# Whole language-model block in raw Bass: embedding gather, chunked tanh recurrence with agreement test, gated projection, top-1 expert dispatch and pipelined expert loop

A Trainium2 kernel in raw Bass, reviewed for correctness before it was run.

## The reference

~~~python
import numpy as np
import jax
import jax.numpy as jnp
def _softmax(x, axis=-1):
    return jax.nn.softmax(x, axis=axis)
def _gelu(x):
    return jax.nn.gelu(x, approximate=True)
def _silu(x):
    return jax.nn.silu(x)
def _sigmoid(x):
    return jax.nn.sigmoid(x)
def _layernorm(x, axis=-1, eps=1e-05):
    m = jnp.mean(x, axis=axis, keepdims=True)
    v = jnp.var(x, axis=axis, keepdims=True)
    return (x - m) / jnp.sqrt(v + eps)
def _scatter_add(tgt, idx, src, axis=0):
    return tgt.at[idx].add(src)
def _segment_sum(src, seg, n):
    return jax.ops.segment_sum(src, seg, n)
kernel_name = 'mk_lm_tower_d1_tok_ids512_r4_99c064'
def setup_inputs(seed: int=0):
    np.random.seed(seed)
    _w = jnp.asarray
    def _rec_inputs():
        import jax
        import jax.numpy as jnp
        _rk = jax.random.key(seed)
        x = jax.random.randint(jax.random.fold_in(_rk, 1), (4, 512), 0, 12564, jnp.int32)
        return x
    x = _rec_inputs()
    def _L0_tok_setup():
        import jax, jax.numpy as jnp
        import numpy as np
        VOCAB = 50257
        PROJ_DIM = 128
        B, S = (8, 1024)
        key = jax.random.key(seed)
        kx, kw = jax.random.split(key)
        x = jax.random.randint(kx, (B, S), 0, VOCAB)
        W = jax.random.normal(kw, (PROJ_DIM, VOCAB), dtype=jnp.float32) * 0.02
        return {'x': x, 'W': W}
    _L0_tok_all = _L0_tok_setup()
    _L0_tok_in = {k: v for k, v in _L0_tok_all.items() if k in ('W',)}
    del _L0_tok_all
    def _L0_attn_setup():
        import jax, jax.numpy as jnp
        import numpy as np
        BATCH, SEQ, DIN, H, DOUT = (8, 512, 128, 128, 128)
        def _ssm(x, A, B, C):
            xb = jnp.einsum('btd,hd->bth', x, B)
            s0 = jnp.zeros((x.shape[0], A.shape[0]), dtype=x.dtype)
            def step(s, xb_t):
                s = jnp.tanh(s @ A.T + xb_t)
                return (s, s)
            _, states = jax.lax.scan(step, s0, jnp.swapaxes(xb, 0, 1))
            states = jnp.swapaxes(states, 0, 1)
            return jnp.einsum('bth,oh->bto', states, C)
        key = jax.random.key(seed)
        ks = jax.random.split(key, 8)
        s = 1.0 / np.sqrt(H)
        return {'x': jax.random.normal(ks[0], (BATCH, SEQ, DIN), dtype=jnp.float32), 'A': jax.random.normal(ks[1], (H, H), dtype=jnp.float32) * s, 'B': jax.random.normal(ks[2], (H, DIN), dtype=jnp.float32) * s, 'C': jax.random.normal(ks[3], (H, H), dtype=jnp.float32) * s, 'Wg': jax.random.normal(ks[4], (H, H), dtype=jnp.float32) * s, 'bg': jnp.zeros((H,), dtype=jnp.float32), 'Wo': jax.random.normal(ks[5], (DOUT, H), dtype=jnp.float32) * s, 'bo': jnp.zeros((DOUT,), dtype=jnp.float32)}
    _L0_attn_all = _L0_attn_setup()
    _L0_attn_in = {k: v for k, v in _L0_attn_all.items() if k in ('A', 'B', 'C', 'Wg', 'bg', 'Wo', 'bo')}
    del _L0_attn_all
    def _L0_ffn_setup():
        import jax, jax.numpy as jnp
        import numpy as np
        E = 8
        K = 1
        D = 128
        I = 512
        B, T = (2, 512)
        key = jax.random.key(seed)
        ks = jax.random.split(key, 7)
        s = 0.02
        x = jax.random.normal(ks[0], (B, T, D), jnp.float32)
        gate_w = jax.random.normal(ks[1], (E, D), jnp.float32) * s
        w1 = jax.random.normal(ks[2], (E, I, D), jnp.float32) * s
        w2 = jax.random.normal(ks[3], (E, D, I), jnp.float32) * s
        w3 = jax.random.normal(ks[4], (E, I, D), jnp.float32) * s
        sw1 = jax.random.normal(ks[5], (I, D), jnp.float32) * s
        sw2 = jax.random.normal(ks[6], (D, I), jnp.float32) * s
        return {'x': x, 'gate_w': gate_w, 'w1': w1, 'w2': w2, 'w3': w3, 'sw1': sw1, 'sw2': sw2}
    _L0_ffn_all = _L0_ffn_setup()
    _L0_ffn_in = {k: v for k, v in _L0_ffn_all.items() if k in ('gate_w', 'w1', 'w2', 'w3', 'sw1', 'sw2')}
    del _L0_ffn_all
    return {'x': x, 'L0_tok_W': _L0_tok_in['W'], 'L0_attn_A': _L0_attn_in['A'], 'L0_attn_B': _L0_attn_in['B'], 'L0_attn_C': _L0_attn_in['C'], 'L0_attn_Wg': _L0_attn_in['Wg'], 'L0_attn_bg': _L0_attn_in['bg'], 'L0_attn_Wo': _L0_attn_in['Wo'], 'L0_attn_bo': _L0_attn_in['bo'], 'L0_ffn_gate_w': _L0_ffn_in['gate_w'], 'L0_ffn_w1': _L0_ffn_in['w1'], 'L0_ffn_w2': _L0_ffn_in['w2'], 'L0_ffn_w3': _L0_ffn_in['w3'], 'L0_ffn_sw1': _L0_ffn_in['sw1'], 'L0_ffn_sw2': _L0_ffn_in['sw2']}
def reference(x, L0_tok_W, L0_attn_A, L0_attn_B, L0_attn_C, L0_attn_Wg, L0_attn_bg, L0_attn_Wo, L0_attn_bo, L0_ffn_gate_w, L0_ffn_w1, L0_ffn_w2, L0_ffn_w3, L0_ffn_sw1, L0_ffn_sw2):
    import jax
    import jax.numpy as jnp
    def _L0_tok_ref(x, W):
        import jax, jax.numpy as jnp
        import numpy as np
        VOCAB = 50257
        PROJ_DIM = 128
        B, S = (8, 1024)
        return jnp.take(W.T, x, axis=0)
    def _L0_attn_ref(x, A, B, C, Wg, bg, Wo, bo):
        import jax, jax.numpy as jnp
        import numpy as np
        BATCH, SEQ, DIN, H, DOUT = (8, 512, 128, 128, 128)
        def _ssm(x, A, B, C):
            xb = jnp.einsum('btd,hd->bth', x, B)
            s0 = jnp.zeros((x.shape[0], A.shape[0]), dtype=x.dtype)
            def step(s, xb_t):
                s = jnp.tanh(s @ A.T + xb_t)
                return (s, s)
            _, states = jax.lax.scan(step, s0, jnp.swapaxes(xb, 0, 1))
            states = jnp.swapaxes(states, 0, 1)
            return jnp.einsum('bth,oh->bto', states, C)
        h = _ssm(x, A, B, C)
        gated = jax.nn.sigmoid(jnp.einsum('bth,gh->btg', h, Wg) + bg) * h
        return jnp.einsum('bth,oh->bto', gated, Wo) + bo
    def _L0_ffn_ref(x, gate_w, w1, w2, w3, sw1, sw2):
        import jax, jax.numpy as jnp
        import numpy as np
        E = 8
        K = 1
        D = 128
        I = 512
        B, T = (2, 512)
        xf = x.reshape(-1, D)
        logits = xf @ gate_w.T
        wts, idx = jax.lax.top_k(logits, K)
        wts = jax.nn.softmax(wts, axis=-1)
        comb = jnp.einsum('nke,nk->ne', jax.nn.one_hot(idx, E, dtype=xf.dtype), wts)
        h = jax.nn.silu(jnp.einsum('nd,eid->nei', xf, w1)) * jnp.einsum('nd,eid->nei', xf, w3)
        y = jnp.einsum('nei,edi->nd', h * comb[:, :, None], w2)
        y = y + jax.nn.gelu(xf @ sw1.T, approximate=False) @ sw2.T
        return y.reshape(x.shape)
    h = _L0_tok_ref(x, L0_tok_W)
    h = h + _L0_attn_ref(_layernorm(h, axis=-1), L0_attn_A, L0_attn_B, L0_attn_C, L0_attn_Wg, L0_attn_bg, L0_attn_Wo, L0_attn_bo)
    h = h + _L0_ffn_ref(_layernorm(h, axis=-1), L0_ffn_gate_w, L0_ffn_w1, L0_ffn_w2, L0_ffn_w3, L0_ffn_sw1, L0_ffn_sw2)
    return h
_drawn_inputs = setup_inputs
def setup_inputs(seed=0):
    import zlib
    import numpy as np
    out = dict(_drawn_inputs(seed))
    spreads = {'L0_attn_bg': (0.0, 0.1), 'L0_attn_bo': (0.0, 0.1)}
    factors = {}
    for name, (base, spread) in spreads.items():
        noise = np.random.default_rng([zlib.crc32(name.encode()), seed]).standard_normal(out[name].shape)
        drawn = base * np.exp(spread * noise) if base else spread * noise
        out[name] = jnp.asarray(drawn.astype(out[name].dtype))
    for name, factor in factors.items():
        out[name] = (out[name] * factor).astype(out[name].dtype)
    return out
~~~

## The kernel

A first version; none has passed the check yet.

The kernel computes embedding, layer norm, a tanh state-space recurrence with gating, a second layer norm, and a top-1 mixture of eight experts plus a shared feed-forward path. The 512-step recurrence is cut into 16 chunks that run side by side. Each chunk is warmed up for 48 steps from zero, and chunk boundaries are compared on the chip, with a sequential fallback if they disagree. Tokens are ranked per expert, scattered into 128-row blocks in DRAM, and processed by a software-pipelined loop over 23 blocks whose expert weights are picked by register. All synchronisation is by hand-written semaphores.

~~~python
from contextlib import ExitStack
import numpy as np
import concourse.bass as bass
from concourse import mybir
P = 128
BATCH, SEQ = 4, 512
EXPERTS, INNER = 8, 512
CHUNK = 32
CHUNKS = SEQ // CHUNK
WARM = 48
COLS = CHUNKS * BATCH
PADC = 2 * BATCH
XW = COLS + PADC
STEPS = WARM + CHUNK
MAIN = (1 + WARM) * COLS
TILES = BATCH * SEQ // P
GROUPS = TILES // 4
GC = 4 * P
IC = INNER // P
BLOCKS = TILES + EXPERTS - 1
ROW = P + 2
NO_ROW = 4096
EPS = 1e-5
TOL = 2.0 ** -18
F32 = mybir.dt.float32
I32 = mybir.dt.int32
ALU = mybir.AluOpType
ACT = mybir.ActivationFunctionType
AX = mybir.AxisListType
C_IDENT, C_RANK, C_ONES, C_REV, C_CARRY, C_BLOCK, C_EPS, C_POW = 0, 128, 256, 384, 512, 640, 824, 840
C_END = 856
def shape_constants():
    c = np.zeros((P, C_END), np.float32)
    j = np.arange(P)
    c[:, C_IDENT:C_IDENT + P] = np.eye(P)
    c[:, C_RANK:C_RANK + P] = -(j[:, None] >= j[None, :]).astype(np.float32)
    c[:, C_ONES:C_ONES + P] = 1.0
    c[:, C_REV:C_REV + P] = np.tile(EXPERTS - np.arange(EXPERTS), TILES)
    c[:, C_CARRY:C_CARRY + P] = np.tile(np.arange(TILES) > 0, EXPERTS)
    c[:, C_BLOCK:C_BLOCK + BLOCKS * EXPERTS] = np.repeat(np.arange(BLOCKS), EXPERTS)
    c[:, C_EPS:C_EPS + TILES] = EPS
    c[:, C_POW:C_POW + TILES] = -0.5
    return c
def row_ids():
    q, t = np.arange(P)[:, None], np.arange(TILES)[None, :]
    pos = (q // BATCH % CHUNKS) * CHUNK + 2 * t + q // COLS
    return np.stack([(q % BATCH) * SEQ + pos, t * P + q], -1).astype(np.int32)
def build(nc, tok, ids, consts, emb, sq, bg, bo, gate, w1, w3, w2, sw1, sw2, out, dispatch, resid):
    with ExitStack() as ctx:
        def sb(name, shape, dt=F32):
            return ctx.enter_context(nc.sbuf_tensor(name, shape, dt))
        def sem(name):
            return ctx.enter_context(nc.semaphore(name))
        bank = [ctx.enter_context(nc.psum_tensor(f"bank{i}", [P, 512], F32)) for i in range(8)]
        tok_sb = sb("tok_sb", [P, TILES], I32)
        cst = sb("cst", [P, C_END])
        sq_sb = sb("sq_sb", [P, 5, P])
        bg_sb = sb("bg_sb", [P, 1])
        half_bg = sb("half_bg", [P, 1])
        bo_sb = sb("bo_sb", [P, P])
        gate_sb = sb("gate_sb", [P, EXPERTS])
        w1_sb = sb("w1_sb", [P, EXPERTS * INNER])
        w3_sb = sb("w3_sb", [P, EXPERTS * INNER])
        w2_sb = sb("w2_sb", [P, EXPERTS * INNER])
        sw1_sb = sb("sw1_sb", [P, INNER])
        sw2_sb = sb("sw2_sb", [P, IC, P])
        ident = cst[:, C_IDENT:C_IDENT + P]
        ones = cst[:, C_ONES:C_ONES + P]
        at, bt, ct, wgt, wot = (sq_sb[:, i, :] for i in range(5))
        emb_rows = sb("emb_rows", [P, TILES, P])
        stats = sb("stats", [P, TILES, 6])
        meanvar = sb("meanvar", [P, TILES, 2])
        vareps = sb("vareps", [P, TILES])
        rstd = sb("rstd", [P, TILES])
        norm_rows = sb("norm_rows", [P, TILES, P])
        x_in = sb("x_in", [P, CHUNK * XW])
        states = sb("states", [P, (1 + STEPS) * COLS])
        piece = sb("piece", [P, CHUNK, BATCH])
        diff = sb("diff", [P, COLS - BATCH])
        diff2 = sb("diff2", [P, COLS - BATCH])
        close = sb("close", [P, COLS - BATCH])
        close_row = sb("close_row", [P, 1])
        agree = sb("agree", [1, 1])
        agree_i = sb("agree_i", [1, 1], I32)
        resid_bo = sb("resid_bo", [P, TILES, P])
        hid = sb("hid", [P, 2, GC])
        gate_t = sb("gate_t", [P, 2, GC])
        gated = sb("gated", [P, 2, GC])
        attn_out = sb("attn_out", [P, TILES, P])
        stats2 = sb("stats2", [P, TILES, 6])
        meanvar2 = sb("meanvar2", [P, TILES, 2])
        vareps2 = sb("vareps2", [P, TILES])
        rstd2 = sb("rstd2", [P, TILES])
        rows = sb("rows", [P, TILES, ROW])
        x_ffn = sb("x_ffn", [P, TILES * P])
        ET = EXPERTS * TILES
        top = sb("top", [P, TILES])
        is_top = sb("is_top", [P, ET])
        rev_top = sb("rev_top", [P, ET])
        first_rev = sb("first_rev", [P, TILES])
        onehot = sb("onehot", [P, ET])
        upto = sb("upto", [P, ET])
        place = sb("place", [P, ET])
        place_all = sb("place_all", [P, ET])
        place_own = sb("place_own", [P, ET])
        blocks_i0 = sb("blocks_i0", [P, EXPERTS], I32)
        blocks_i = sb("blocks_i", [P, EXPERTS], I32)
        blocks_end = sb("blocks_end", [P, EXPERTS])
        blocks_start = sb("blocks_start", [P, EXPERTS])
        slot_f = sb("slot_f", [P, TILES])
        slot_i = sb("slot_i", [P, TILES], I32)
        past = sb("past", [1, BLOCKS * EXPERTS])
        block_expert_f = sb("block_expert_f", [1, BLOCKS])
        block_expert = sb("block_expert", [1, BLOCKS], I32)
        fill = sb("fill", [P, ROW])
        ids_all = sb("ids_all", [P, BLOCKS, 2])
        act_sh = sb("act_sh", [P, 2, IC, GC])
        base = sb("base", [P, TILES, P])
        xblk = sb("xblk", [P, 2, P])
        xblk_t = sb("xblk_t", [P, 2, P])
        silu = sb("silu", [P, 2, INNER])
        prod = sb("prod", [P, 2, INNER])
        prod_t = sb("prod_t", [P, 2, INNER])
        idb = [sb(f"idb{i}", [P, 2], I32) for i in range(2)]
        res_blk = [sb(f"res_blk{i}", [P, P]) for i in range(2)]
        out_blk = [sb(f"out_blk{i}", [P, P]) for i in range(2)]
        tok_in, small_in, weights_in = sem("tok_in"), sem("small_in"), sem("weights_in")
        sh_weights_in = sem("sh_weights_in")
        ids_in, filled, fill_stored = sem("ids_in"), sem("filled"), sem("fill_stored")
        gathered = [sem(f"gathered{g}") for g in range(GROUPS)]
        dve_step, pool_step = sem("dve_step"), sem("pool_step")
        var_ready, rstd_ready, norm_ready = sem("var_ready"), sem("rstd_ready"), sem("norm_ready")
        norm_turned, x_ready, pads_zero = sem("norm_turned"), sem("x_ready"), sem("pads_zero")
        pre_ready, state_ready = sem("pre_ready"), sem("state_ready")
        close_ready, close_turned, agree_ready = sem("close_ready"), sem("close_turned"), sem("agree_ready")
        seq_pre, seq_state, seq_kept = sem("seq_pre"), sem("seq_state"), sem("seq_kept")
        bg_ready, resid_ready = sem("bg_ready"), sem("resid_ready")
        c_done, hid_ready, wg_done, tanh_ready, gated_ready, wo_done, attn_ready = (
            sem(n) for n in ("c_done", "hid_ready", "wg_done", "tanh_ready", "gated_ready", "wo_done", "attn_ready"))
        var2_ready, rstd2_ready, rows_ready, rows_turned, xffn_ready, logits_done = (
            sem(n) for n in ("var2_ready", "rstd2_ready", "rows_ready", "rows_turned", "xffn_ready", "logits_done"))
        onehot_ready, counts_done, slots_ready, experts_ready = (
            sem(n) for n in ("onehot_ready", "counts_done", "slots_ready", "experts_ready"))
        dispatched = sem("dispatched")
        up_done, gelu_done, down_done, base_ready, base_stored = (
            sem(n) for n in ("up_done", "gelu_done", "down_done", "base_ready", "base_stored"))
        all_ids_in = sem("all_ids_in")
        xblk_in = [sem(f"xblk_in{i}") for i in range(2)]
        res_in = [sem(f"res_in{i}") for i in range(2)]
        out_stored = [sem(f"out_stored{i}") for i in range(2)]
        id_copied, blk_turned, xt_ready, h_done, silu_ready, prod_ready, prod_turned, prodt_ready, y_done, outb_ready = (
            sem(n) for n in ("id_copied", "blk_turned", "xt_ready", "h_done", "silu_ready", "prod_ready",
                             "prod_turned", "prodt_ready", "y_done", "outb_ready"))
        res_zero = sem("res_zero")
        block = ctx.enter_context(nc.Block())
        def pipelined(eng, body, lag):
            lo = lag if lag % 2 == 0 else lag + 1
            hi = lo + (BLOCKS - lo) // 2 * 2
            for k in range(lo):
                body(k, k % 2, k)
            with eng.Fori(0, (hi - lo) // 2) as m:
                for u in range(2):
                    body(m * 2 + (lo + u), u, None)
            for k in range(hi, BLOCKS + lag):
                body(k, k % 2, k)
        def pair_count(k, u, unit):
            return (k - u) * (unit // 2) + unit
        @block.sync
        def _(sp):
            sp.dma_start(tok_sb[:], tok).then_inc(tok_in, 16)
            sp.dma_start(cst[:], consts).then_inc(small_in, 16)
            sp.dma_start(sq_sb[:], sq).then_inc(small_in, 16)
            sp.dma_start(bg_sb[:], bg).then_inc(small_in, 16)
            sp.dma_start(bo_sb[:], bo.to_broadcast([P, P])).then_inc(small_in, 16)
            sp.dma_start(gate_sb[:], gate).then_inc(small_in, 16)
            sp.dma_start(rows[:].bitcast(I32)[:, :, P:ROW], ids).then_inc(ids_in, 16)
            sp.wait_ge(filled, 2)
            sp.dma_start(dispatch.rearrange("(k p) c -> p k c", p=P),
                         fill[:].unsqueeze(1).to_broadcast([P, BLOCKS, ROW])).then_inc(fill_stored, 16)
            sp.dma_start(sw1_sb[:], sw1).then_inc(sh_weights_in, 16)
            sp.dma_start(sw2_sb[:], sw2).then_inc(sh_weights_in, 16)
            sp.dma_start(w1_sb[:], w1).then_inc(weights_in, 16)
            sp.dma_start(w3_sb[:], w3).then_inc(weights_in, 16)
            sp.dma_start(w2_sb[:], w2).then_inc(weights_in, 16)
            sp.wait_ge(dispatched, 16 * TILES)
            sp.dma_start(ids_all[:], dispatch.rearrange("(k p) c -> p k c", p=P)[:, :, P:ROW]).then_inc(all_ids_in, 16)
            def load_block(k, u, static):
                if static is None or static >= 2:
                    sp.wait_ge(blk_turned, k - 1)
                sp.dma_start(xblk[:, u, :], dispatch[bass.ds(k * P, P), 0:P]).then_inc(xblk_in[u], 16)
            for k in range(2):
                load_block(k, k, k)
            for g in range(GROUPS):
                sp.wait_ge(base_ready, g + 1)
                sp.dma_start(resid.rearrange("(t p) d -> p t d", p=P)[:, 4 * g:4 * g + 4, :],
                             base[:, 4 * g:4 * g + 4, :]).then_inc(base_stored, 16)
            with sp.Fori(0, (BLOCKS - 3) // 2) as m:
                for u in range(2):
                    load_block(m * 2 + (2 + u), u, None)
            load_block(BLOCKS - 1, (BLOCKS - 1) % 2, BLOCKS - 1)
            for u in range(2):
                sp.wait_ge(out_stored[u], 16 * len(range(u, BLOCKS, 2)))
        @block.gpsimd
        def _(pool):
            pool.wait_ge(tok_in, 16)
            for t in range(TILES):
                pool.indirect_dma_start(out=emb_rows[:, t, :], out_offset=None, in_=emb,
                                        in_offset=bass.IndirectOffsetOnAxis(ap=tok_sb[:, t:t + 1], axis=0),
                                        ).then_inc(gathered[t // 4], 16)
            pool.memset(fill[:, 0:P], 0.0).then_inc(filled, 1)
            pool.memset(fill[:].bitcast(I32)[:, P:ROW], NO_ROW).then_inc(filled, 1)
            pool.wait_ge(small_in, 80)
            for g in range(GROUPS):
                ts = slice(4 * g, 4 * g + 4)
                pool.wait_ge(var_ready, g + 1)
                pool.tensor_tensor(rstd[:, ts], vareps[:, ts], cst[:, C_POW:C_POW + 4], ALU.pow).then_inc(rstd_ready, 1)
            for g in range(GROUPS):
                ts = slice(4 * g, 4 * g + 4)
                pool.tensor_tensor(resid_bo[:, ts, :], emb_rows[:, ts, :],
                                   bo_sb[:].unsqueeze(1).to_broadcast([P, 4, P]), ALU.add).then_inc(resid_ready, 1)
            for i in range(2):
                pool.memset(res_blk[i][:], 0.0).then_inc(res_zero, 1)
            for g in range(GROUPS):
                ts = slice(4 * g, 4 * g + 4)
                pool.wait_ge(var2_ready, g + 1)
                pool.tensor_tensor(rstd2[:, ts], vareps2[:, ts], cst[:, C_POW:C_POW + 4], ALU.pow).then_inc(rstd2_ready, 1)
            pool.wait_ge(fill_stored, 16)
            pool.wait_ge(ids_in, 16)
            pool.wait_ge(rows_ready, TILES)
            pool.wait_ge(slots_ready, 1)
            for t in range(TILES):
                pool.indirect_dma_start(out=dispatch, out_offset=bass.IndirectOffsetOnAxis(ap=slot_i[:, t:t + 1], axis=0),
                                        in_=rows[:, t, :], in_offset=None).then_inc(dispatched, 16)
            pool.wait_ge(all_ids_in, 16)
            pool.wait_ge(res_zero, 2)
            last_row = pool.to_reg(TILES * P - 1)
            def step(k, u, static):
                if static is None or static < BLOCKS:
                    if static is None or static >= 2:
                        pool.wait_ge(out_stored[u], pair_count(k - 2, u, 16))
                    pool.tensor_copy(idb[u][:], ids_all[:].bitcast(I32).rearrange("p k c -> p (k c)")[:, bass.ds(k * 2, 2)]
                                     ).then_inc(id_copied, 1)
                    pool.wait_ge(base_stored, 16 * GROUPS)
                    pool.wait_ge(id_copied, k + 1)
                    pool.indirect_dma_start(out=res_blk[u][:], out_offset=None, in_=resid,
                                            in_offset=bass.IndirectOffsetOnAxis(ap=idb[u][:, 1:2], axis=0),
                                            bounds_check=last_row, oob_is_err=False).then_inc(res_in[u], 16)
                if static is None or static >= 1:
                    pool.wait_ge(all_ids_in, 16)
                    pool.wait_ge(outb_ready, k)
                    pool.indirect_dma_start(out=out, out_offset=bass.IndirectOffsetOnAxis(ap=idb[1 - u][:, 0:1], axis=0),
                                            in_=out_blk[1 - u][:], in_offset=None,
                                            bounds_check=last_row, oob_is_err=False).then_inc(out_stored[1 - u], 16)
            pipelined(pool, step, 1)
        @block.tensor
        def _(pe):
            pe.wait_ge(small_in, 80)
            for g in range(GROUPS):
                if g >= 2:
                    pe.wait_ge(x_ready, g - 1)
                for i in range(4):
                    t = 4 * g + i
                    pe.wait_ge(norm_ready, t + 1)
                    mm = pe.transpose(bank[g % 2][:, i * P:(i + 1) * P], norm_rows[:, t, :], ident)
                mm.then_inc(norm_turned, 1)
            pe.wait_ge(x_ready, GROUPS)
            pe.wait_ge(pads_zero, 1)
            for i in range(STEPS):
                shift = -((i - WARM) // CHUNK)
                p = (i - WARM) % CHUNK
                x_at = p * XW + PADC - shift * BATCH
                pre = bank[i % 2][:, 0:COLS]
                pe.matmul(pre, bt, x_in[:, x_at:x_at + COLS], start=True, stop=False)
                pe.wait_ge(state_ready, i + 1)
                pe.matmul(pre, at, states[:, i * COLS:(i + 1) * COLS], start=False, stop=True).then_inc(pre_ready, 1)
            pe.wait_ge(close_ready, 1)
            pe.transpose(bank[2][0:1, 0:P], close_row[:, 0:1], ident).then_inc(close_turned, 1)
            pe.wait_ge(agree_ready, 1)
            ok = pe.value_load(agree_i[0:1, 0:1], min_val=0, max_val=1)
            with pe.If(ok == 0):
                with pe.Fori(0, CHUNKS) as c:
                    for p in range(CHUNK):
                        pre = bank[p % 2][:, 0:BATCH]
                        pe.matmul(pre, bt, x_in[:, bass.ds(c * BATCH + (p * XW + PADC), BATCH)], start=True, stop=False)
                        pe.wait_ge(seq_state, c * CHUNK + (p + 1))
                        pe.matmul(pre, at, piece[:, (p - 1) % CHUNK, :], start=False, stop=True).then_inc(seq_pre, 1)
                pe.wait_ge(seq_kept, CHUNKS)
            pe.wait_ge(state_ready, 1 + STEPS)
            for s in range(GROUPS + 4):
                if s < GROUPS:
                    g = s
                    if g >= 2:
                        pe.wait_ge(hid_ready, g - 1)
                    pe.matmul(bank[g % 2][:], ct, states[:, MAIN + g * GC:MAIN + (g + 1) * GC], start=True, stop=True
                              ).then_inc(c_done, 1)
                if 0 <= s - 1 < GROUPS:
                    g = s - 1
                    pe.wait_ge(hid_ready, g + 1)
                    if g >= 2:
                        pe.wait_ge(tanh_ready, g - 1)
                    pe.matmul(bank[2 + g % 2][:], wgt, hid[:, g % 2, :], start=True, stop=True).then_inc(wg_done, 1)
                if 0 <= s - 2 < GROUPS:
                    g = s - 2
                    pe.wait_ge(gated_ready, g + 1)
                    if g >= 2:
                        pe.wait_ge(attn_ready, g - 1)
                    for i in range(4):
                        mm = pe.matmul(bank[4 + g % 2][:, i * P:(i + 1) * P], gated[:, g % 2, i * P:(i + 1) * P], wot,
                                       start=True, stop=True)
                    mm.then_inc(wo_done, 1)
                if 0 <= s - 4 < GROUPS:
                    g = s - 4
                    if g >= 1:
                        pe.wait_ge(xffn_ready, g)
                    for i in range(4):
                        pe.wait_ge(rows_ready, 4 * g + i + 1)
                        mm = pe.transpose(bank[6][:, i * P:(i + 1) * P], rows[:, 4 * g + i, 0:P], ident)
                    mm.then_inc(rows_turned, 1)
                    pe.wait_ge(xffn_ready, g + 1)
                    for i in range(4):
                        t = 4 * g + i
                        mm = pe.matmul(bank[7][:, t * EXPERTS:(t + 1) * EXPERTS], x_ffn[:, t * P:(t + 1) * P], gate_sb[:],
                                       start=True, stop=True)
                    if g == GROUPS - 1:
                        mm.then_inc(logits_done, 1)
            def up(g):
                for i in range(IC):
                    n = g * IC + i
                    if n >= 2:
                        pe.wait_ge(gelu_done, n - 1)
                    pe.matmul(bank[n % 2][:], sw1_sb[:, i * P:(i + 1) * P], x_ffn[:, g * GC:(g + 1) * GC],
                              start=True, stop=True).then_inc(up_done, 1)
            def down(g):
                pe.wait_ge(gelu_done, (g + 1) * IC)
                if g >= 2:
                    pe.wait_ge(base_ready, g - 1)
                for t in range(4):
                    for i in range(IC):
                        mm = pe.matmul(bank[2 + g % 2][:, t * P:(t + 1) * P], act_sh[:, g % 2, i, t * P:(t + 1) * P],
                                       sw2_sb[:, i, :], start=(i == 0), stop=(i == IC - 1))
                mm.then_inc(down_done, 1)
            pe.wait_ge(sh_weights_in, 32)
            up(0)
            pe.wait_ge(onehot_ready, 1)
            pe.matmul(bank[4][:, 0:P], ones, onehot[:], start=True, stop=True)
            pe.matmul(bank[5][:, 0:P], cst[:, C_RANK:C_RANK + P], onehot[:], start=True, stop=True).then_inc(counts_done, 1)
            up(1)
            down(0)
            up(2)
            down(1)
            up(3)
            down(2)
            down(3)
            pe.wait_ge(weights_in, 48)
            pe.wait_ge(experts_ready, 1)
            pe.wait_ge(base_ready, GROUPS)
            def turn_block(k, u):
                pe.wait_ge(xblk_in[u], pair_count(k, u, 16))
                pe.transpose(bank[5][:, 0:P], xblk[:, u, :], ident).then_inc(blk_turned, 1)
            def step(k, u, static):
                live = lambda d: static is None or 0 <= static - d < BLOCKS
                if live(0):
                    e = pe.value_load(block_expert[0:1, bass.ds(k, 1)], min_val=0, max_val=EXPERTS - 1)
                    pe.wait_ge(xt_ready, k + 1)
                    if static is None or static >= 2:
                        pe.wait_ge(prod_ready, k - 1)
                    pe.matmul(bank[u][:], xblk_t[:, u, :], w1_sb[:, bass.ds(e * INNER, INNER)], start=True, stop=True
                              ).then_inc(h_done, 1)
                    pe.matmul(bank[2 + u][:], xblk_t[:, u, :], w3_sb[:, bass.ds(e * INNER, INNER)], start=True, stop=True
                              ).then_inc(h_done, 1)
                if live(-1):
                    turn_block(k + 1, 1 - u)
                if live(1):
                    pe.wait_ge(prod_ready, k)
                    if static is None or static >= 2:
                        pe.wait_ge(prodt_ready, k - 1)
                    for i in range(IC):
                        mm = pe.transpose(bank[4][:, i * P:(i + 1) * P], prod[:, 1 - u, i * P:(i + 1) * P], ident)
                    mm.then_inc(prod_turned, 1)
                if live(2):
                    e2 = pe.value_load(block_expert[0:1, bass.ds(k - 2, 1)], min_val=0, max_val=EXPERTS - 1)
                    pe.wait_ge(prodt_ready, k - 1)
                    if static is None or static >= 3:
                        pe.wait_ge(outb_ready, k - 2)
                    for i in range(IC):
                        mm = pe.matmul(bank[6][:, 0:P], prod_t[:, u, i * P:(i + 1) * P],
                                       w2_sb[:, bass.ds(e2 * INNER + i * P, P)], start=(i == 0), stop=(i == IC - 1))
                    mm.then_inc(y_done, 1)
            turn_block(0, 0)
            pipelined(pe, step, 2)
        @block.scalar
        def _(act):
            for g in range(GROUPS):
                act.wait_ge(norm_turned, g + 1)
                dst = x_in[:, 8 * g * XW:(8 * g + 8) * XW].rearrange("h (p k) -> h p k", k=XW)[:, :, PADC:XW]
                act.activation(dst, bank[g % 2][:].rearrange("h (p k) -> h p k", k=COLS), ACT.Copy).then_inc(x_ready, 1)
            for i in range(STEPS):
                act.wait_ge(pre_ready, i + 1)
                act.activation(states[:, (i + 1) * COLS:(i + 2) * COLS], bank[i % 2][:, 0:COLS], ACT.Tanh
                               ).then_inc(state_ready, 1)
            act.wait_ge(agree_ready, 1)
            ok = act.value_load(agree_i[0:1, 0:1], min_val=0, max_val=1)
            with act.If(ok == 0):
                with act.Fori(0, CHUNKS) as c:
                    for p in range(CHUNK):
                        act.wait_ge(seq_pre, c * CHUNK + (p + 1))
                        act.activation(piece[:, p, :], bank[p % 2][:, 0:BATCH], ACT.Tanh).then_inc(seq_state, 1)
                    act.wait_ge(seq_state, c * CHUNK + (CHUNK + 1))
                    act.activation(states[:, MAIN:].rearrange("h (p k) -> h p k", k=COLS)[:, :, bass.ds(c * BATCH, BATCH)],
                                   piece[:], ACT.Copy).then_inc(seq_kept, 1)
            act.wait_ge(bg_ready, 1)
            for s in range(GROUPS + 2):
                if s < GROUPS:
                    g = s
                    act.wait_ge(wg_done, g + 1)
                    if g >= 2:
                        act.wait_ge(gated_ready, g - 1)
                    act.activation(gate_t[:, g % 2, :], bank[2 + g % 2][:], ACT.Tanh, bias=half_bg[:, 0:1], scale=0.5
                                   ).then_inc(tanh_ready, 1)
                if s >= 2:
                    g = s - 2
                    act.wait_ge(rows_turned, g + 1)
                    act.activation(x_ffn[:, g * GC:(g + 1) * GC], bank[6][:], ACT.Copy).then_inc(xffn_ready, 1)
            for n in range(GROUPS * IC):
                g, i = divmod(n, IC)
                act.wait_ge(up_done, n + 1)
                if g >= 2:
                    act.wait_ge(down_done, g - 1)
                act.activation(act_sh[:, g % 2, i, :], bank[n % 2][:], ACT.Gelu).then_inc(gelu_done, 1)
            def step(k, u, static):
                if static is None or static < BLOCKS:
                    act.wait_ge(h_done, k * 2 + 1)
                    if static is None or static >= 2:
                        act.wait_ge(prod_ready, k - 1)
                    act.activation(silu[:, u, :], bank[u][:], ACT.Silu).then_inc(silu_ready, 1)
                if static is None or static >= 1:
                    act.wait_ge(prod_turned, k)
                    if static is None or static >= 3:
                        act.wait_ge(y_done, k - 2)
                    act.activation(prod_t[:, 1 - u, :], bank[4][:], ACT.Copy).then_inc(prodt_ready, 1)
            pipelined(act, step, 1)
        @block.vector
        def _(dve):
            n_step = [0]
            def then_wait(ins):
                n_step[0] += 1
                ins.then_inc(dve_step, 1)
                dve.wait_ge(dve_step, n_step[0])
            dve.memset(states[:, 0:COLS], 0.0)
            dve.memset(piece[:, CHUNK - 1, :], 0.0).then_inc(seq_state, 1)
            dve.memset(x_in[:].rearrange("h (p k) -> h p k", k=XW)[:, :, 0:PADC], 0.0).then_inc(pads_zero, 1)
            dve.memset(diff[:], 0.0).then_inc(state_ready, 1)
            dve.wait_ge(small_in, 80)
            dve.tensor_scalar(half_bg[:], bg_sb[:], 0.5, None, ALU.mult).then_inc(bg_ready, 1)
            def statistics(src, st, mv, ve, g, ready):
                for t in range(4 * g, 4 * g + 4):
                    ins = dve.bn_stats(st[:, t, :], src[:, t, :])
                then_wait(ins)
                for t in range(4 * g, 4 * g + 4):
                    ins = dve.bn_aggr(mv[:, t, :], st[:, t, :])
                then_wait(ins)
                ts = slice(4 * g, 4 * g + 4)
                dve.tensor_scalar(ve[:, ts], mv[:, ts, 1], EPS, None, ALU.add).then_inc(ready, 1)
            def normalise(dst, src, mv, rs, g, rs_ready, ready):
                dve.wait_ge(rs_ready, g + 1)
                for t in range(4 * g, 4 * g + 4):
                    dve.tensor_scalar(dst[:, t, 0:P], src[:, t, :], mv[:, t, 0:1], rs[:, t:t + 1],
                                      ALU.subtract, ALU.mult).then_inc(ready, 1)
            for g in range(GROUPS):
                dve.wait_ge(gathered[g], 64)
                statistics(emb_rows, stats, meanvar, vareps, g, var_ready)
            for g in range(GROUPS):
                normalise(norm_rows, emb_rows, meanvar, rstd, g, rstd_ready, norm_ready)
            dve.wait_ge(state_ready, 1 + STEPS)
            then_wait(dve.tensor_tensor(diff[:], states[:, MAIN - COLS + BATCH:MAIN],
                                        states[:, STEPS * COLS:(1 + STEPS) * COLS - BATCH], ALU.subtract))
            then_wait(dve.tensor_tensor(diff2[:], diff[:], diff[:], ALU.mult))
            then_wait(dve.tensor_scalar(close[:], diff2[:], TOL * TOL, None, ALU.is_le))
            dve.tensor_reduce(close_row[:], close[:], AX.X, ALU.min).then_inc(close_ready, 1)
            dve.wait_ge(close_turned, 1)
            then_wait(dve.tensor_reduce(agree[:], bank[2][0:1, 0:P], AX.X, ALU.min))
            dve.tensor_copy(agree_i[:], agree[:]).then_inc(agree_ready, 1)
            for s in range(GROUPS + 3):
                if s < GROUPS:
                    g = s
                    dve.wait_ge(c_done, g + 1)
                    if g >= 2:
                        dve.wait_ge(wg_done, g - 1)
                    dve.tensor_copy(hid[:, g % 2, :], bank[g % 2][:]).then_inc(hid_ready, 1)
                if 0 <= s - 1 < GROUPS:
                    g = s - 1
                    dve.wait_ge(tanh_ready, g + 1)
                    dve.wait_ge(hid_ready, g + 1)
                    if g >= 2:
                        dve.wait_ge(wo_done, g - 1)
                    dve.scalar_tensor_tensor(out=gated[:, g % 2, :], in0=gate_t[:, g % 2, :], scalar=1.0,
                                             in1=hid[:, g % 2, :], op0=ALU.add, op1=ALU.mult).then_inc(gated_ready, 1)
                if 0 <= s - 2 < GROUPS:
                    g = s - 2
                    ts = slice(4 * g, 4 * g + 4)
                    dve.wait_ge(wo_done, g + 1)
                    dve.wait_ge(resid_ready, g + 1)
                    dve.scalar_tensor_tensor(out=attn_out[:, ts, :], in0=bank[4 + g % 2][:].rearrange("q (t d) -> q t d", t=4),
                                             scalar=0.5, in1=resid_bo[:, ts, :], op0=ALU.mult, op1=ALU.add
                                             ).then_inc(attn_ready, 1)
                    dve.wait_ge(attn_ready, g + 1)
                    statistics(attn_out, stats2, meanvar2, vareps2, g, var2_ready)
                if 0 <= s - 3 < GROUPS:
                    normalise(rows, attn_out, meanvar2, rstd2, s - 3, rstd2_ready, rows_ready)
            te = lambda ap: ap.rearrange("q (t e) -> q t e", e=EXPERTS)
            et = lambda ap: ap.rearrange("q (e t) -> q t e", e=EXPERTS)
            over = lambda ap: ap.unsqueeze(2).to_broadcast([P, TILES, EXPERTS])
            logits = bank[7][:, 0:ET]
            rev = cst[:, C_REV:C_REV + ET]
            dve.wait_ge(logits_done, 1)
            then_wait(dve.tensor_reduce(top[:], te(logits), AX.X, ALU.max))
            then_wait(dve.tensor_tensor(te(is_top[:]), te(logits), over(top[:]), ALU.is_ge))
            then_wait(dve.tensor_tensor(rev_top[:], is_top[:], rev, ALU.mult))
            then_wait(dve.tensor_reduce(first_rev[:], te(rev_top[:]), AX.X, ALU.max))
            dve.tensor_tensor(et(onehot[:]), te(rev), over(first_rev[:]), ALU.is_equal).then_inc(onehot_ready, 1)
            dve.wait_ge(counts_done, 1)
            dve.wait_ge(onehot_ready, 1)
            then_wait(dve.tensor_tensor_scan(upto[:], cst[:, C_CARRY:C_CARRY + ET], bank[4][:, 0:ET], 0.0,
                                             ALU.mult, ALU.add))
            then_wait(dve.tensor_tensor(place[:], bank[5][:, 0:ET], upto[:], ALU.add))
            counts = upto[:].rearrange("q (e t) -> q e t", e=EXPERTS)[:, :, TILES - 1]
            then_wait(dve.tensor_scalar(blocks_i0[:], counts, float(P - 1), None, ALU.add))
            then_wait(dve.tensor_scalar(blocks_i[:], blocks_i0[:], 7, None, ALU.logical_shift_right))
            then_wait(dve.tensor_tensor_scan(blocks_end[:], cst[:, C_ONES:C_ONES + EXPERTS], blocks_i[:], 0.0,
                                             ALU.mult, ALU.add))
            then_wait(dve.tensor_tensor(blocks_start[:], blocks_end[:], blocks_i[:], ALU.subtract))
            e_t = lambda ap: ap.rearrange("q (e t) -> q e t", e=EXPERTS)
            then_wait(dve.scalar_tensor_tensor(out=e_t(place_all[:]),
                                               in0=blocks_start[:].unsqueeze(2).to_broadcast([P, EXPERTS, TILES]),
                                               scalar=float(P), in1=e_t(place[:]), op0=ALU.mult, op1=ALU.add))
            then_wait(dve.tensor_tensor(place_own[:], place_all[:], onehot[:], ALU.mult))
            then_wait(dve.tensor_reduce(slot_f[:], et(place_own[:]), AX.X, ALU.add))
            dve.tensor_copy(slot_i[:], slot_f[:]).then_inc(slots_ready, 1)
            k_e = lambda ap: ap.rearrange("q (k e) -> q k e", e=EXPERTS)
            then_wait(dve.tensor_tensor(k_e(past[:]), k_e(cst[0:1, C_BLOCK:C_BLOCK + BLOCKS * EXPERTS]),
                                        blocks_end[0:1, :].unsqueeze(1).to_broadcast([1, BLOCKS, EXPERTS]), ALU.is_ge))
            then_wait(dve.tensor_reduce(block_expert_f[:], k_e(past[:]), AX.X, ALU.add))
            dve.tensor_scalar(block_expert[:], block_expert_f[:], float(EXPERTS - 1), None, ALU.min
                              ).then_inc(experts_ready, 1)
            for g in range(GROUPS):
                ts = slice(4 * g, 4 * g + 4)
                dve.wait_ge(down_done, g + 1)
                dve.tensor_tensor(base[:, ts, :], bank[2 + g % 2][:].rearrange("q (t d) -> q t d", t=4),
                                  attn_out[:, ts, :], ALU.add).then_inc(base_ready, 1)
            def take_turned(k, u):
                dve.wait_ge(blk_turned, k + 1)
                dve.tensor_copy(xblk_t[:, u, :], bank[5][:, 0:P]).then_inc(xt_ready, 1)
            def step(k, u, static):
                live = lambda d: static is None or 0 <= static - d < BLOCKS
                if live(-1):
                    take_turned(k + 1, 1 - u)
                if live(0):
                    dve.wait_ge(silu_ready, k + 1)
                    dve.wait_ge(h_done, k * 2 + 2)
                    if static is None or static >= 2:
                        dve.wait_ge(prod_turned, k - 1)
                    dve.tensor_tensor(prod[:, u, :], bank[2 + u][:], silu[:, u, :], ALU.mult).then_inc(prod_ready, 1)
                if live(2):
                    dve.wait_ge(y_done, k - 1)
                    dve.wait_ge(res_in[u], pair_count(k - 2, u, 16))
                    if static is None or static >= 4:
                        dve.wait_ge(out_stored[u], pair_count(k - 4, u, 16))
                    dve.tensor_tensor(out_blk[u][:], bank[6][:, 0:P], res_blk[u][:], ALU.add).then_inc(outb_ready, 1)
            take_turned(0, 0)
            pipelined(dve, step, 2)
_ARGS = ("tok", "ids", "consts", "emb", "sq", "bg", "bo", "gate", "w1", "w3", "w2", "sw1", "sw2")
def kernel(x, L0_tok_W, L0_attn_A, L0_attn_B, L0_attn_C, L0_attn_Wg, L0_attn_bg, L0_attn_Wo, L0_attn_bo,
           L0_ffn_gate_w, L0_ffn_w1, L0_ffn_w2, L0_ffn_w3, L0_ffn_sw1, L0_ffn_sw2):
    import concourse.bacc as bacc
    from concourse.bass_utils import run_bass_kernel_spmd
    row = np.ascontiguousarray
    tok = np.asarray(x).reshape(BATCH, CHUNKS, TILES, 2).transpose(3, 1, 0, 2).reshape(P, TILES)
    arrays = {
        "tok": row(tok),
        "ids": row_ids(),
        "consts": shape_constants(),
        "emb": row(np.asarray(L0_tok_W).T),
        "sq": row(np.stack([np.asarray(w).T for w in (L0_attn_A, L0_attn_B, L0_attn_C, L0_attn_Wg, L0_attn_Wo)], 1)),
        "bg": row(np.asarray(L0_attn_bg).reshape(P, 1)),
        "bo": row(np.asarray(L0_attn_bo).reshape(1, P)),
        "gate": row(np.asarray(L0_ffn_gate_w).T),
        "w1": row(np.asarray(L0_ffn_w1).transpose(2, 0, 1).reshape(P, EXPERTS * INNER)),
        "w3": row(np.asarray(L0_ffn_w3).transpose(2, 0, 1).reshape(P, EXPERTS * INNER)),
        "w2": row(np.asarray(L0_ffn_w2).reshape(EXPERTS, P, IC, P).transpose(3, 0, 2, 1).reshape(P, EXPERTS * INNER)),
        "sw1": row(np.asarray(L0_ffn_sw1).T),
        "sw2": row(np.asarray(L0_ffn_sw2).reshape(P, IC, P).transpose(2, 1, 0)),
    }
    nc = bacc.Bacc("TRN2", target_bir_lowering=False, num_devices=1)
    aps = [nc.dram_tensor(n, arrays[n].shape, mybir.dt.from_np(arrays[n].dtype), kind="ExternalInput").ap()
           for n in _ARGS]
    out = nc.dram_tensor("out", (BATCH * SEQ, P), F32, kind="ExternalOutput").ap()
    dispatch = nc.dram_tensor("dispatch", (BLOCKS * P, ROW), F32).ap()
    resid = nc.dram_tensor("resid", (TILES * P, P), F32).ap()
    build(nc, *aps, out, dispatch, resid)
    got = run_bass_kernel_spmd(nc, [arrays], core_ids=[0])
    return got.results[0]["out"].reshape(BATCH, SEQ, P)
~~~

## The check

The check is the build for the chip, then a run in the instruction-level simulator with its race detector on. The run must end, and the outputs must be finite and agree with the reference within bounds. The ways it can end:

A. it passes
B. a data race: two accesses to the same memory (SBUF, PSUM or DRAM) that nothing orders, a PSUM bank conflict among them
C. a semaphore race: a wait that different increments can meet, or an increment or clear that is not ordered with a wait and can change what the wait sees
D. deadlock or hang: instructions wait on each other for ever, whether the build finds the cycle, the simulator stops, or the run times out
E. NaN or inf turns up in an output or on the way
F. wrong values: finite, but they differ from the reference by more than the check allows
G. a read of memory that was never written or still holds another tile's data, or an access out of bounds
H. the build refuses the kernel: no space, an operand or instruction that the hardware rules do not allow, or a check of the builder such as low-precision accumulation
I. the chip stops the program with an error

## The review, before the run

**Space.** The SBUF tensors add up to about 200,500 bytes per partition. The Trainium skill's SBUF page gives about 208 KiB usable, so they fit. All eight PSUM banks are taken, and about 70 semaphores are used.

**Recurrence.**
- Step i writes `bank[i % 2]`. PE passed `state_ready >= i` in step i-1, so the tanh of step i-2 has finished with that bank.
- `state_ready` has two writers, DVE once and ACT 80 times. ACT's first increment depends on PE having seen DVE's, so the order is fixed.
- Shifts 2, 1 and 0 read from `p*72 + 8 - 4*shift`, which never goes below the zeroed pad.
- Slot 48 is compared with slot 80 of the previous chunk, 60 columns each.
- Contraction is roughly 0.63 per step, so 48 steps leave about 1e-9. That is far under `TOL` of 3.8e-6, so the fallback should not run.

**Attention pipeline.** Banks 0/1, 2/3, 4/5 and 6 are each reused only after `hid_ready`, `tanh_ready`, `attn_ready` and `xffn_ready` respectively. ACT blocks at s=2 on `rows_turned`. PE reaches that transpose needing only tanh 0 to 2, so there is no cycle. `rows_ready` counts 4 per group, 16 in all.

**Routing.**
- `C_RANK` gives minus the count of j >= m. Adding the inclusive prefix `upto` gives a zero-based rank.
- `C_CARRY` resets the scan at t=0 of each expert.
- The worst case is 16+8-1 = 23 blocks, which matches `BLOCKS`.
- Slots are unique. Padding rows carry 4096, which exceeds `last_row` 2047 and is skipped on both gather and scatter. `res_blk` is zeroed first, so skipped rows stay finite.
- Ids travel as raw int bits in F32 DMAs without a cast.

**Shared path.** `down` accumulates four column groups one after another in a bank. The has_written clearing described in the Trainium skill's PSUM page is harmless here, because each group ends before the next starts.

**Expert loop.**
- `pipelined` covers k=0,1 statically, 2..21 in ten trips, then the tail 22..23 or 22..24. SP loads 0, 1, 2..21 and 22.
- `pair_count(k-4, u, 16)` is 0 at k=2 and k=3, so the early waits are vacuous as intended.
- `bank[u]` and `bank[2 + u]` wait on `prod_ready >= k-1`; bank 4 on `prodt_ready`; bank 5 on `xt_ready`; bank 6 on `outb_ready`.
- `xblk_t[1-u]` is rewritten only after `blk_turned`, which follows the older matmuls in PE order.
- `xblk_in`, `res_in` and `out_stored` each have one DMA in flight per semaphore. The shared totals (`small_in` 80, `weights_in` 48, `dispatched` 256, `base_stored` 64) are waited for in full.
- The final waits are 192 and 176, for 12 and 11 stores.

**Same-engine hazards.** DVE read-after-write pairs go through `then_wait` or a named semaphore. Pool waits on `id_copied` before the DMA that uses `idb`. Several places rely on a later increment covering earlier work of the same in-order engine, such as `memset(diff[:], 0.0).then_inc(state_ready, 1)`.

**Least trust.** `dve.tensor_copy(hid[:, g % 2, :], ...)` for g=2 overwrites what the gated step of g=0 reads. Only DVE program order separates them, since neither `c_done` nor `wg_done` waits on that read. This is write-after-read on an in-order engine, so it should be accepted.

Second is concurrent indirect scatter. The 16 writes to `dispatch`, and the last two stores to `out`, can overlap in time. Their rows are disjoint, so only a whole-tensor view of the destination would object.

Third is builder acceptance: int32 `blocks_i` beside F32 in `tensor_tensor_scan`, pow on the GpSimd engine, and many register-valued waits in the fallback body.

**Numerics.** Everything is fp32. The softmax of a single top logit is 1, so the one-hot selection is exact. The sigmoid is formed as 0.5(1 + tanh(z/2)), with `half_bg` and the 0.5 applied later.

A 60, B 13, C 4, D 4, E 1, F 5, G 2, H 10, I 1.

Forecast: A

## The result

The version failed with a data race.

~~~text
RaceCondition: Single-core race (core 0)
WRITE(hid) without proper synchronization with prior op READ(hid) which is DVE instruction #66, but this WRITE is only synchronized with DVE instructions through #64.
Prior Instruction I-2088 : DVE TensorScalarPtr wait:S[hid_ready]>=1 out=[dt.float32@gated_set:[[1024, 128], [1, 512]]] in=[dt.float32@gate_t_set:[[1024, 128], [1, 512]], 1, dt.float32@hid_set:[[1024, 128], [1, 512]]] op0=AluOpType.add reverse0=False op1=AluOpType.mult reverse1=False apply_transpose=False is_tensor_scalar_addr=False is_scalar_tensor_tensor=True is_tensor_tensor_scan=False negate_second_output=False  update:S[gated_ready]++1
Current Instruction I-2091 : DVE TensorCopy wait:S[wg_done]>=1 out=[dt.float32@hid_set:[[1024, 128], [1, 512]]] in=[dt.float32@bank0_set:[[512, 128], [1, 512]]]  update:S[hid_ready]++1
~~~

## The repair

A later version passed the same check. Against the failing version:

~~~diff
--- before.py
+++ after.py
@@ -151,7 +151,7 @@
         id_copied, blk_turned, xt_ready, h_done, silu_ready, prod_ready, prod_turned, prodt_ready, y_done, outb_ready = (
             sem(n) for n in ("id_copied", "blk_turned", "xt_ready", "h_done", "silu_ready", "prod_ready",
                              "prod_turned", "prodt_ready", "y_done", "outb_ready"))
-        res_zero = sem("res_zero")
+        res_zero, first_id_copied = sem("res_zero"), sem("first_id_copied")
         block = ctx.enter_context(nc.Block())
         def pipelined(eng, body, lag):
             lo = lag if lag % 2 == 0 else lag + 1
@@ -239,9 +239,12 @@
                     if static is None or static >= 2:
                         pool.wait_ge(out_stored[u], pair_count(k - 2, u, 16))
                     pool.tensor_copy(idb[u][:], ids_all[:].bitcast(I32).rearrange("p k c -> p (k c)")[:, bass.ds(k * 2, 2)]
-                                     ).then_inc(id_copied, 1)
+                                     ).then_inc(first_id_copied if static == 0 else id_copied, 1)
                     pool.wait_ge(base_stored, 16 * GROUPS)
-                    pool.wait_ge(id_copied, k + 1)
+                    if static == 0:
+                        pool.wait_ge(first_id_copied, 1)
+                    else:
+                        pool.wait_ge(id_copied, k)
                     pool.indirect_dma_start(out=res_blk[u][:], out_offset=None, in_=resid,
                                             in_offset=bass.IndirectOffsetOnAxis(ap=idb[u][:, 1:2], axis=0),
                                             bounds_check=last_row, oob_is_err=False).then_inc(res_in[u], 16)
@@ -486,6 +489,7 @@
                     dve.wait_ge(c_done, g + 1)
                     if g >= 2:
                         dve.wait_ge(wg_done, g - 1)
+                        dve.wait_ge(gated_ready, g - 1)
                     dve.tensor_copy(hid[:, g % 2, :], bank[g % 2][:]).then_inc(hid_ready, 1)
                 if 0 <= s - 1 < GROUPS:
                     g = s - 1
~~~

## Which parts matter

Each of these was run through the same check:

- only the part of the repair at lines 154 to 154 (from `res_zero = sem("res_zero")`) of the failing version: failed with a data race, as before
- only the part of the repair at lines 489 to 489 (from `dve.tensor_copy(hid[:, g % 2, :], bank[g % 2][:]).then_inc(hid_ready, `) of the failing version: passed the check

## Why

**The lines.** `hid` has two slots, chosen by `g % 2`. In the DVE loop over `s`, the copy of group g writes a slot:

`dve.tensor_copy(hid[:, g % 2, :], bank[g % 2][:]).then_inc(hid_ready, 1)`

One value of `s` later, the `scalar_tensor_tensor` for that group reads the slot through `in1=hid[:, g % 2, :]` and raises `gated_ready`. From g = 2 on, the copy waits only on `c_done` and on `dve.wait_ge(wg_done, g - 1)`.

**Order on DVE.** At s=0 the copy of g=0 writes slot 0. At s=1 the copy of g=1 writes slot 1, then the gating instruction of g=0 reads slot 0. At s=2 the copy of g=2 comes first and writes slot 0 again. The message matches this. The current instruction waits for `S[wg_done]>=1` and reads `bank0_set`, which only g=2 does. The prior one waits for `S[hid_ready]>=1`, which is the gating instruction of g=0.

**Where #64 comes from.** The four instructions stand in code order as copy 0, copy 1, gate 0, copy 2. If gate 0 is #66 and the numbering is consecutive, copy 0 is #64. Both waits of copy 2 lead back to copy 0 and to no later DVE instruction:
- `wg_done >= 1` is PE's `wgt` matmul for g=0, which waited for `hid_ready >= 1`.
- `c_done >= 3` is PE's `ct` matmul for g=2, which also waited for `hid_ready >= 1`. PE issues it at its own s=2, before that step's `pe.wait_ge(gated_ready, g + 1)`.

So the waits prove that PE has read slot 0. They do not prove that DVE's own gating instruction has read it. Only queue order separates that read from the write, and the detector did not accept queue order for this pair.

If a wait on one DVE instruction also covers the DVE instructions before it, g=3 was already covered; no run tests g=3 by itself. After gate 1, at s=2, DVE waits for `attn_ready` to reach 1 and then runs the waits in `statistics`, all on instructions issued later than gate 1. The message's wording "through #64" suggests that completion is counted as a prefix.

**The repair.** The added `dve.wait_ge(gated_ready, g - 1)` asks for 1 at g=2, which is gate 0 finished, and for 2 at g=3. Only DVE's gating instruction raises `gated_ready`. Gate 0 stands earlier in DVE's code than copy 2, so the wait adds no cycle. It is a real completion wait on the reader, so it orders the two accesses and does more than quiet the check. That line alone passed.

**The rest.** Declaring `first_id_copied` at line 154 alone failed with the race as before. The Pool hunk, which moves the first `idb` copy to that semaphore and shifts the other waits to `id_copied >= k`, was not run by itself. Since line 489 alone passed without it, it has nothing to do with this fault. No run shows what it is for.

**Not settled.** The sequential fallback has the same pattern on ACT. The copy of `piece` raises `seq_kept`, and the next trip rewrites `piece[:, 0, :]` after waiting only on `seq_pre`. PE's chain to that increment does not pass through `seq_kept`. No output shows whether the branch under `act.If(ok == 0)` ran, so the passing check says little about it. A wait on `seq_kept` there is not run.

## On a chip

Harm on a chip is not shown. The Trainium skill's VectorE page measures stale data for an unwaited same-engine read after write and does not measure a write after read. By that page's model the later copy is not held here, since all operands start at partition 0, so the two could overlap; whether the copy could overtake the reads stays open.

## The review in hindsight

The review named the exact place under "Least trust": the copy for g=2 overwrites what the gating step of g=0 reads, and "neither `c_done` nor `wg_done` waits on that read". That was correct and was the fault that the check raised. It still chose A and gave B 13.

The step that went wrong is the next sentence: "This is write-after-read on an in-order engine, so it should be accepted." It assumed without checking that the detector counts queue order on one engine as synchronisation for this direction. The section "Same-engine hazards" speaks of "DVE read-after-write pairs" and names no write-after-read pair.

The code gave reason to doubt this. The kernel waits on DVE's own semaphores before dependent DVE instructions, as in `then_wait` and `dve.wait_ge(hid_ready, g + 1)`. ACT guards `gate_t`, the other input of the same instruction, with `act.wait_ge(gated_ready, g - 1)`. The writer of `hid` has the same two-slot reuse and no such wait. With no line of code closing the suspicion, it should have decided the forecast.

## What to carry to other kernels

In raw code with rotating slots, list every reader of a slot before the write that reuses it, and find what orders the write after each, such as a completion wait or an explicit drain, including readers on the writer's own engine. A wait that covers another engine's read need not cover the local one, and the race detector here rejected queue order alone for a write after a read. When one instruction reads two rotating buffers, check that both writers are ordered after its completion.
